# A change to a kernel

A Trainium2 kernel in Tile for eight cores. Each change is traced through the code before it is run; then its result is given, and at the end why.

## The inputs

From the reference program:

~~~python
kernel_name = 'mk_decoder_postln_d1_seqx_r8_ee6d6b'
~~~

The reference program's inputs, by name, type and shape, before any split over the cores:

~~~text
x: bfloat16 [2, 512, 128]
ctx_1024: bfloat16 [2, 154, 128]
L0_attn_Wq: bfloat16 [128, 128]
L0_attn_Wk: bfloat16 [128, 128]
L0_attn_Wv: bfloat16 [128, 128]
L0_attn_Wf: bfloat16 [128, 16]
L0_attn_Wbet: bfloat16 [128, 16]
L0_attn_Wo: bfloat16 [128, 128]
L0_attn_delta: bfloat16 [16]
L0_attn_lamb_params: bfloat16 [128]
L0_attn_norm_weight: bfloat16 [128]
L0_attn_gate_w1: bfloat16 [128, 8]
L0_attn_gate_w2: bfloat16 [8, 128]
L0_xattn_Wq: bfloat16 [128, 128]
L0_xattn_bq: bfloat16 [128]
L0_xattn_Wk: bfloat16 [128, 128]
L0_xattn_bk: bfloat16 [128]
L0_xattn_Wv: bfloat16 [128, 128]
L0_xattn_bv: bfloat16 [128]
L0_xattn_Wo: bfloat16 [128, 128]
L0_xattn_bo: bfloat16 [128]
L0_ffn_keys: bfloat16 [16, 128]
L0_ffn_w1: bfloat16 [16, 512, 128]
L0_ffn_b1: bfloat16 [16, 512]
L0_ffn_w2: bfloat16 [16, 128, 512]
L0_ffn_b2: bfloat16 [16, 128]
L0_ffn_rw: bfloat16 [16, 128]
L0_ffn_rb: bfloat16 [16]
~~~

## The kernel

This version passes the check below. Parts that the changes do not touch are left out, as marked.

~~~python
import contextlib
import ml_dtypes
import numpy as np
import concourse.bass as bass
import concourse.tile as tile
from concourse import mybir
BF = mybir.dt.bfloat16
F32 = mybir.dt.float32
AF = mybir.ActivationFunctionType
OP = mybir.AluOpType
AX = mybir.AxisListType.X
P = 128
H = 16
DH = 8
NEG = -30000.0
NK = 154
DUM = (2, 2, 2, 3, 2)
LEAD = 2
WARM = (4, 1, 1, 6, 2, 1, 3, 0, 2, 4)
SPLIT = (0, 3, 6, 9, 12, 14, 16)
EXP = 16
def input_shard_spec():
    return {
        "x": ("core_a", None, None),
        "ctx_1024": ("core_a", None, None),
    }
def _tables():
    idx = np.arange(P)
    ident = (idx[:, None] == idx[None, :]).astype(np.float32)
    le = (idx[:, None] <= idx[None, :]).astype(np.float32)
    gt = (idx[:, None] > idx[None, :]).astype(np.float32)
    neg = np.where(idx[None, :] < idx[:, None], NEG, 0.0)
    block = (idx[:, None] // DH == (np.arange(256)[None, :] // 16)).astype(np.float32)
    ones = np.ones((P, P), np.float32)
    tail = np.zeros((P, 4), np.float32)
    for q in range(4):
        tail[32 * q : 32 * q + 26, q] = 1.0
    hm = (idx[:, None] // DH == np.arange(H)[None, :]).astype(np.float32)
    had = np.array([[1.0]])
    while had.shape[0] < P:
        had = np.block([[had, had], [had, -had]])
    msel = np.repeat((idx[:, None] % DH == np.arange(DH)[None, :]).astype(np.float32), 16, axis=1)
    bf = np.concatenate([ident, le, gt, neg, block, ones, -ident, msel, ones / P, tail, hm, had], axis=1).astype(ml_dtypes.bfloat16)
    rowsel = (idx[:, None] % DH == np.arange(DH)[None, :]).astype(np.float32)
    hmask = (idx[:, None] // DH == np.arange(H)[None, :]).astype(np.float32)
    fp = np.concatenate([rowsel, hmask, ident], axis=1).astype(np.float32)
    per = np.zeros((8, P, 7), np.float32)
    for core in range(8):
        for j in range(3):
            live = j < core % 4
            per[core, :, j] = 1.0 if live else 0.0
            per[core, :, 4 + j] = 0.0 if live else NEG
    return bf, fp, per
def kernel(tc, ins, outs):
    nc = tc.nc
    V, S, G, T, SP = nc.vector, nc.scalar, nc.gpsimd, nc.tensor, nc.sync
    bf_np, fp_np, per_np = _tables()
    bfd = nc.inline_tensor(bf_np, name="tab_bf")
    fpd = nc.inline_tensor(fp_np, name="tab_fp")
    perd = nc.inline_tensor(per_np, name="tab_per")
    out = outs[0]
    with contextlib.ExitStack() as es:
        sb = es.enter_context(tc.sbuf_pool(name="sb", bufs=1))
# ... lines 64 to 67 left out
        def bank(dtype=F32):
            return pp.tile([P, 512 if dtype == F32 else 1024], dtype, name="bank", tag="bank")
        with tc.manual_schedule(engines={V.engine, S.engine, T.engine, G.engine}):
            res = _layer(nc, tc, es, ins, (bfd, fpd, perd), sb, wk_, bank)
            every = sb.tile([P, 8 * P], BF, name="every")
            with tc.collective(replica_groups=[list(range(8))], shared_outs=[every[:]], sems=1) as cc:
# ... lines 74 to 76 left out
        SP.dma_start(out=out[:, :, :].rearrange("b s d -> (b s d)").rearrange("(p f) -> p f", p=P), in_=every[:])
def _layer(nc, tc, es, ins, tabs, sb, wk_, bank):
        V, S, G, T, SP = nc.vector, nc.scalar, nc.gpsimd, nc.tensor, nc.sync
        bfd, fpd, perd = tabs
        xall = sb.tile([P, 4, P], BF, name="xall")
        xo = sb.tile([P, P], BF, name="xo")
        wall = sb.tile([P, 424], BF, name="wall")
        tb = sb.tile([P, 1300], BF, name="tb")
        idt = sb.tile([P, P], BF, name="idt")
        tf = sb.tile([P, 152], F32, name="tf")
        per = sb.tile([P, 7], F32, name="per")
        ident = idt[:]
        le = tb[:, 128:256]
        gt = tb[:, 256:384]
        negm = tb[:, 384:512]
        block = tb[:, 512:768]
        ones = tb[:, 768:896]
        nident = tb[:, 896:1024]
        avg = tb[:, 1152:1280]
        tailm = tb[:, 1280:1284]
        msel = tb[:, 1024:1152]
        hmb = tb[:, 1284:1300]
        rowsel = tf[:, 0:8]
        hmask = tf[:, 8:24]
        identf = tf[:, 24:152]
        xb = ins["x"][0]
        had = sb.tile([P, P], BF, name="had")
        wz = sb.tile([P, 512], BF, name="wz")
        V.memset(wz[:], 0.0)
        S.preload_act_table_set("natural_log_exp_and_others")
        pec = T.partition_id() % 4
        delta = sb.tile([P, H], BF, name="delta")
        lamp = sb.tile([P, P], BF, name="lamp")
        gw2 = sb.tile([8, P], BF, name="gw2")
        SP.dma_start(out=xall[:], in_=xb.rearrange("(c p) d -> p c d", p=P))
        S.dma_start(out=idt[:], in_=bfd[:, 0:128])
        SP.dma_start(out=wall[:, 384:400], in_=ins["L0_attn_Wf"][:, :])
        SP.dma_start(out=wall[:, 400:416], in_=ins["L0_attn_Wbet"][:, :])
        S.dma_start(out=tb[:, 1152:1300], in_=bfd[:, 1152:1300])
        G.dma_start(out=lamp[:], in_=ins["L0_attn_lamb_params"][:].rearrange("(o n) -> o n", o=1).broadcast_to([P, P]))
        G.dma_start(out=delta[:], in_=ins["L0_attn_delta"][:].rearrange("(o n) -> o n", o=1).broadcast_to([P, H]))
        S.dma_start(out=wall[:, 128:256], in_=ins["L0_attn_Wk"][:, :])
        SP.dma_start(out=wall[:, 256:384], in_=ins["L0_attn_Wv"][:, :])
        G.dma_start(out=wall[:, 0:128], in_=ins["L0_attn_Wq"][:, :])
        SP.dma_start(out=tb[:, 0:1152], in_=bfd[:, 0:1152])
        pid = SP.partition_id()
        SP.dma_start(out=per[:], in_=perd[bass.ds(pid, 1), :, :].rearrange("o p c -> (o p) c"))
        w1T = [sb.tile([P, 4, 512], BF, name=f"w1T{e}") for e in range(4)]
        w2T = [sb.tile([P, 4, 512], BF, name=f"w2T{e}") for e in range(4)]
        def load_w1(e4):
            SP.dma_start_transpose(out=w1T[e4][:].rearrange("p e f -> p (e f)"), in_=ins["L0_ffn_w1"][4 * e4 : 4 * e4 + 4].rearrange("e f d -> (e f) d"))
        def load_w2(e4):
            SP.dma_start_transpose(out=w2T[e4][:], in_=ins["L0_ffn_w2"][4 * e4 : 4 * e4 + 4].rearrange("e d f -> (e d) f"))
        SP.dma_start(out=tf[:], in_=fpd[:, :])
        SP.dma_start(out=wall[:, 416:424], in_=ins["L0_attn_gate_w1"][:, :])
        SP.dma_start(out=gw2[:], in_=ins["L0_attn_gate_w2"][:, :])
        cx0 = sb.tile([P, P], BF, name="cx0")
        cx1 = sb.tile([26, P], BF, name="cx1")
        SP.dma_start(out=cx0[:], in_=ins["ctx_1024"][0][0:128, :])
        SP.dma_start(out=cx1[:], in_=ins["ctx_1024"][0][128:154, :])
        xw = sb.tile([P, 4, P], BF, name="xw")
        for n_, nm in ((1, "Wk"), (2, "Wv")):
            SP.dma_start(out=xw[:, n_], in_=ins["L0_xattn_" + nm][:, :])
        xbc = sb.tile([P, 3], BF, name="xbc")
        for n_, nm in ((1, "bk"), (2, "bv")):
            G.dma_start(out=xbc[:, n_ : n_ + 1], in_=ins["L0_xattn_" + nm][:].rearrange("(p o) -> p o", o=1))
        SP.dma_start(out=xo[:], in_=xb[bass.ds((pid % 4) * P, P), :])
        for n_, nm in ((0, "Wq"), (3, "Wo")):
            SP.dma_start(out=xw[:, n_], in_=ins["L0_xattn_" + nm][:, :])
        Wo = sb.tile([P, P], BF, name="Wo")
        SP.dma_start(out=Wo[:], in_=ins["L0_attn_Wo"][:, :])
        nw = sb.tile([P, 1], BF, name="nw")
        SP.dma_start(out=nw[:], in_=ins["L0_attn_norm_weight"][:].rearrange("(p o) -> p o", o=1))
        bo = sb.tile([P, P], BF, name="bo")
        SP.dma_start(out=bo[:], in_=ins["L0_xattn_bo"][:].rearrange("(o n) -> o n", o=1).broadcast_to([P, P]))
        keys = sb.tile([16, P], BF, name="keys")
        rw = sb.tile([16, P], BF, name="rw")
        rb = sb.tile([16, 1], BF, name="rb")
        SP.dma_start(out=keys[:], in_=ins["L0_ffn_keys"][:, :])
        SP.dma_start(out=rw[:], in_=ins["L0_ffn_rw"][:, :])
        SP.dma_start(out=rb[:], in_=ins["L0_ffn_rb"][:].rearrange("(p o) -> p o", o=1))
        b2 = sb.tile([P, P], BF, name="b2")
        V.memset(b2[:], 0.0)
        SP.dma_start(out=b2[0:16], in_=ins["L0_ffn_b2"][:, :])
        SP.dma_start(out=had[:], in_=bfd[:, 1300:1428])
        bo_c = sb.tile([P, 1], BF, name="bo_c")
        SP.dma_start(out=bo_c[:], in_=ins["L0_xattn_bo"][:].rearrange("(p o) -> p o", o=1))
        for e4 in range(4):
            load_w1(e4)
        for e4 in range(4):
            load_w2(e4)
        p2 = sb.tile([P, H, 32], BF, name="p2")
        V.memset(p2[:], 0.0)
        eps6 = sb.tile([P, 1], F32, name="eps6")
        eps5 = sb.tile([P, 1], F32, name="eps5")
        V.memset(eps6[:], 1e-6)
        V.memset(eps5[:], 1e-5)
        mhalf = sb.tile([P, 1], F32, name="mhalf")
        V.memset(mhalf[:], -0.5)
        onesf = sb.tile([16, P], F32, name="onesf")
        V.memset(onesf[:], 1.0)
        cxt4 = sb.tile([P, 4, 32], BF, name="cxt4")
        V.memset(cxt4[:], 0.0)
        va = sb.tile([P, H, 9], BF, name="va")
        V.memset(va[:], 1.0)
        vt9 = sb.tile([P, H, 9], BF, name="vt9")
        V.memset(vt9[:], 1.0)
        def warm(n, cols=512, after=None):
            wp = bank()
            lhs = wz[:, 0:128] if after is None else after
            for _ in range(n):
                T.matmul(wp[0 : lhs.shape[1], 0:cols], lhsT=lhs, rhs=wz[:, 0:cols], start=True, stop=True)
        warm(4)
        xT = sb.tile([P, 4, P], BF, name="xT")
        tp0 = bank(BF)
        T.transpose(tp0[:, 0:128], xall[:].rearrange("p c d -> p (c d)")[:, bass.ds(pec * P, P)], ident)
        for j in range(3):
            T.transpose(tp0[:, 128 * (j + 1) : 128 * (j + 2)], xall[:, j], ident)
        V.tensor_copy(xT[:], tp0[:, 0:512].rearrange("p (c t) -> p c t", c=4))
        kvpool = tc.psum_pool(name="kvp", bufs=1)
        kvc = kvpool.__enter__()
        kb_ = kvc.tile([P, 4, P], F32, name="kb_")
        vb_ = kvc.tile([P, 4, P], F32, name="vb_")
        zb = bank()
        z4 = zb[:, 0:128].rearrange("p (c n) -> p c n", c=4)
        for c in range(4):
            T.matmul(z4[:, c], lhsT=xT[:, c], rhs=wall[:, 384:416], start=(c == 0), stop=False, skip_group_check=True)
        T.matmul(z4[:, :, 0:16], lhsT=avg, rhs=delta[:].rearrange("p (o h) -> p o h", o=1).broadcast_to([P, 4, 16]), start=False, stop=True, skip_group_check=True)
        kTb = bank()
        ssb = bank()
        qb = ssb[:, 256:384]
        T.matmul(kTb[:], lhsT=wall[:, 128:256], rhs=xT[:].rearrange("p c t -> p (c t)"), start=True, stop=True)
        for c in range(4):
            T.matmul(kb_[:, c], lhsT=xT[:, c], rhs=wall[:, 128:256], start=(c == 0), stop=(c == 3), skip_group_check=True)
        for c in range(4):
            T.matmul(vb_[:, c], lhsT=xT[:, c], rhs=wall[:, 256:384], start=(c == 0), stop=(c == 3), skip_group_check=True)
        T.matmul(qb, lhsT=xT[:, 0], rhs=wall[:, 0:128], start=True, stop=True, skip_group_check=True)
        T.matmul(ssb[:, 128:256], lhsT=wall[:, 0:128], rhs=xT[:, 0], start=True, stop=True, skip_group_check=True)
        sqT = sb.tile([P, 5, P], BF, name="sqT")
        def norms(c0, c1):
            for c in range(c0, c1):
                T.matmul(ssb[:, 16 * c : 16 * c + 16], lhsT=sqT[:, c], rhs=hmb, start=True, stop=True, skip_group_check=True)
        lam = sb.tile([P, P], F32, name="lam")
        lam2 = sb.tile([P, P], F32, name="lam2")
        S.activation(lam[:], lamp[:], AF.Abs)
        S.activation(lam[:], lam[:], AF.Exp, scale=-1.0)
        G.tensor_scalar(out=lam2[:], in0=lamp[:], scalar1=0.0, scalar2=0.25, op0=OP.max, op1=OP.add)
        S.activation(lam[:], lam[:], AF.Ln, bias=1.0)
        G.tensor_tensor(out=lam[:], in0=lam[:], in1=lam2[:], op=OP.add)
        az = sb.tile([P, 4, 32], F32, name="az")
        lnk = sb.tile([P, 5, 16], F32, name="lnk")
        kraw = sb.tile([P, 4, P], BF, name="kraw")
# ... lines 229 to 237 left out
        ls = sb.tile([P, 4, 32], F32, name="ls")
        V.scalar_tensor_tensor(out=ls[:], in0=z4, scalar=0.0, in1=az[:], op0=OP.min, op1=OP.subtract)
        mlf = sb.tile([P, 3, 16], BF, name="mlf")
        V.tensor_tensor(out=mlf[:], in0=ls[:, 1:4, 0:16], in1=per[:, 0:3].rearrange("p (c o) -> p c o", o=1).broadcast_to([P, 3, 16]), op=OP.mult)
        lbm = sb.tile([P, 4, 16], F32, name="lbm")
        G.tensor_tensor(out=lbm[:], in0=ls[:, :, 16:32], in1=per[:, 3:7].rearrange("p (c o) -> p c o", o=1).broadcast_to([P, 4, 16]), op=OP.add)
        L = sb.tile([P, H, P], BF, name="L")
        def lop(eng, h):
            if eng is S:
                S.activation(L[:, h], le, AF.Copy, scale=ls[:, 0, h : h + 1])
            elif eng is V:
                V.tensor_scalar(out=L[:, h], in0=le, scalar1=ls[:, 0, h : h + 1], scalar2=None, op0=OP.mult)
            else:
                G.tensor_scalar(out=L[:, h], in0=le, scalar1=ls[:, 0, h : h + 1], scalar2=1.0, op0=OP.mult, op1=OP.mult)
        X = sb.tile([P, 4, 16, 2], F32, name="X")
# ... lines 253 to 271 left out
        V.scalar_tensor_tensor(out=X[:, :, :, 1], in0=lnk[:, 0:4], scalar=-0.5, in1=lbm[:], op0=OP.mult, op1=OP.add)
        lop(V, 6)
        V.tensor_tensor(out=X[:, 1:4, :, 1], in0=X[:, 1:4, :, 1], in1=rps[:, 0:48].rearrange("p (c h) -> p c h", c=3), op=OP.add)
        lop(V, 7)
        V.scalar_tensor_tensor(out=X[:, :, :, 0], in0=lnk[:, 0:4], scalar=-0.5, in1=X[:, :, :, 1], op0=OP.mult, op1=OP.add)
# ... lines 277 to 280 left out
        kvs = sb.tile([P, 4, H, 2, 8], BF, name="kvs")
# ... lines 282 to 284 left out
        lfrep = sb.tile([P, H, 8], BF, name="lfrep")
        G.tensor_copy(lfrep[:], ls[:, 0, 0:16].rearrange("p (h o) -> p h o", o=1).broadcast_to([P, H, 8]))
        rq = sb.tile([P, 16], F32, name="rq")
        D = sb.tile([P, H, P], BF, name="D")
# ... lines 289 to 306 left out
        E = sb.tile([P, P], BF, name="E")
# ... lines 308 to 313 left out
        U = sb.tile([P, H, 8, 16], BF, name="U")
        def uop(eng, h0, h1):
            n = h1 - h0
            eng.tensor_tensor(
                out=U[:, h0:h1], in0=kraw[:, 0, 8 * h0 : 8 * h1].rearrange("p (h i o) -> p h i o", i=8, o=1).broadcast_to([P, n, 8, 16]),
                in1=kvs[:, 0, h0:h1].rearrange("p h a j -> p h (a j)").rearrange("p h (o j) -> p h o j", o=1).broadcast_to([P, n, 8, 16]), op=OP.mult)
        M = sb.tile([P, H, 8, 16], BF, name="M")
        smask = sb.tile([P, 256], BF, name="smask")
        def mop(hb):
            V.tensor_tensor(
                out=M[:, hb : hb + 4], in0=smask[:].rearrange("p (h o j) -> p h o j", o=1, j=16)[:, hb : hb + 4].broadcast_to([P, 4, 8, 16]),
                in1=msel.rearrange("p (o i j) -> p o i j", o=1, i=8).broadcast_to([P, 4, 8, 16]), op=OP.mult)
        Mm = sb.tile([P, H, 9, 8], F32, name="Mm")
        W = sb.tile([P, H, 8, 9, 8], F32, name="W")
# ... lines 328 to 331 left out
        V.tensor_tensor(out=smask[:], in0=sps[:, 0:256], in1=block, op=OP.mult)
# ... lines 333 to 337 left out
        V.tensor_tensor(out=Mm[:, :, 8, 0:1], in0=qb.rearrange("p (h i) -> p h i", i=8)[:, :, 0:1], in1=rq[:].rearrange("p (h o) -> p h o", o=1), op=OP.mult)
# ... lines 339 to 341 left out
        Hb = sb.tile([P, H, 8, 8], BF, name="Hb")
        def du(b):
            for hh in range(4):
                h = 4 * b + hh
                T.matmul(hps[b][:, 128 * hh : 128 * hh + 128], lhsT=D[:, h], rhs=U[:, h].rearrange("p i j -> p (i j)"), start=(hh == 0), stop=False, skip_group_check=True)
        def em(b):
            T.matmul(hps[b][:], lhsT=E[:], rhs=M[:, 4 * b : 4 * b + 4].rearrange("p h i j -> p (h i j)"), start=False, stop=True, skip_group_check=True)
            h4 = hps[b][:].rearrange("p (h i j) -> p h i j", h=4, i=8)
            S.activation(Mm[:, 4 * b : 4 * b + 4, 0:8, 0], h4[:, :, :, 0], AF.Copy)
            S.activation(W[:, 4 * b : 4 * b + 4, 1:8, 0:8, 0].rearrange("p h j r -> p h r j"), h4[:, :, :, 1:8], AF.Copy)
        lam3 = lam[:].rearrange("p (h i) -> p h i", i=8)
        def ridge(h0, h1):
            wd = W[:, h0:h1].rearrange("p h j r s -> p h (j r s)")[:, :, 80:576:80]
            G.tensor_tensor(out=wd, in0=wd, in1=lam3[:, h0:h1, 1:8], op=OP.add)
        du(0)
        du(2)
# ... lines 358 to 365 left out
        for b in range(4):
            h4 = hps[b][:].rearrange("p (h i j) -> p h i j", h=4, i=8)
            S.activation(Hb[:, 4 * b : 4 * b + 4].rearrange("p h j i -> p h i j"), h4[:, :, :, 8:16], AF.Copy, scale=-1.0)
        kvpool.__exit__(None, None, None)
        pt = es.enter_context(tc.psum_pool(name="pt", bufs=2))
        gps = bank()
        T.matmul(gps[0:8, 0:128], lhsT=wall[:, 416:424], rhs=xT[:, 0], start=True, stop=True)
        g1 = sb.tile([8, P], BF, name="g1")
        S.activation(g1[:], gps[0:8, 0:128], AF.Copy)
        cps = bank(BF)
        T.transpose(cps[:, 0:128], cx0[:], ident)
        T.transpose(cps[:, 128:154], cx1[:], ident[0:26, 0:26])
        cxT = sb.tile([P, NK], BF, name="cxT")
        S.activation(cxT[:], cps[:, 0:NK], AF.Copy)
        gps2 = bank()
        T.matmul(gps2[:, 0:128], lhsT=g1[:], rhs=gw2[:], start=True, stop=True)
        gz = sb.tile([P, P], F32, name="gz")
        ga = sb.tile([P, P], F32, name="ga")
        S.activation(gz[:], gps2[:, 0:128], AF.Relu, scale=-1.0)
        S.activation(ga[:], gps2[:, 0:128], AF.Abs)
        sc = 1.0 / np.sqrt(8.0)
        bks = sb.tile([P, 1], F32, name="bks")
        G.tensor_scalar(out=bks[:], in0=xbc[:, 1:2], scalar1=float(sc), scalar2=1.0, op0=OP.mult, op1=OP.mult)
        kps = bank()
        T.matmul(kps[:, 0:NK], lhsT=xw[:, 1], rhs=cxT[:], start=True, stop=True)
        kT = sb.tile([P, NK], F32, name="kT")
        S.activation(kT[:], kps[:, 0:NK], AF.Identity, bias=bks[:, 0:1], scale=float(sc))
        S.activation(ga[:], ga[:], AF.Exp, scale=-1.0)
        kbk = sb.tile([P, H, NK], BF, name="kbk")
        vt = sb.tile([P, 4, 4, 9], BF, name="vt")
        bvb = sb.tile([P, P], BF, name="bvb")
        bob = sb.tile([P, P], BF, name="bob")
        nwf = sb.tile([P, 1], F32, name="nwf")
        Wo2 = sb.tile([P, P], BF, name="Wo2")
        WoT = sb.tile([P, 2, P], BF, name="WoT")
        Woh = sb.tile([P, 2, P], BF, name="Woh")
        Wqh = sb.tile([P, P], BF, name="Wqh")
        w1h = sb.tile([P, EXP, 512], BF, name="w1h")
        k2 = sb.tile([16, P], F32, name="k2")
        ks = sb.tile([16, 1], F32, name="ks")
        hid = sb.tile([16, 16], BF, name="hid")
        cst = sb.tile([16, 1], F32, name="cst")
        cd = sb.tile([16, 16], F32, name="cd")
        constb = sb.tile([P, 16], F32, name="constb")
        wrT = sb.tile([P, 16], F32, name="wrT")
        wrN = sb.tile([P, 2, 16], BF, name="wrN")
        wrF = sb.tile([P, 16], F32, name="wrF")
        wrH = sb.tile([P, 2, 16], BF, name="wrH")
        x1h = sb.tile([P, P], BF, name="x1h")
        x2h = sb.tile([P, P], BF, name="x2h")
        def kb_mask(eng, h):
            if eng is S:
                S.activation(kbk[:, h], kT[:], AF.Copy, scale=hmask[:, h : h + 1])
            else:
                G.tensor_scalar(out=kbk[:, h], in0=kT[:], scalar1=hmask[:, h : h + 1], scalar2=1.0, op0=OP.mult, op1=OP.mult)
        def values():
            S.activation(cxt4[:, :, 0:26], cxT[:, 128:154].rearrange("p (o k) -> p o k", o=1).broadcast_to([P, 4, 26]), AF.Copy)
            vps = bank()
            T.matmul(vps[:, 0:128], lhsT=cxT[:, 0:128], rhs=xw[:, 2], start=True, stop=True)
            T.matmul(vps[:, 128:256], lhsT=cxt4[:].rearrange("p a b -> p (a b)"), rhs=xw[:, 2], start=True, stop=True)
            S.activation(va[:, :, 0:8], vps[:, 0:128].rearrange("p (h i) -> p h i", i=8), AF.Copy)
            S.activation(ga[:], ga[:], AF.Ln, bias=1.0)
            S.activation(vt9[:, :, 0:8], vps[:, 128:256].rearrange("p (h i) -> p h i", i=8), AF.Copy)
        def gate_sum():
            G.tensor_tensor(out=gz[:], in0=gz[:], in1=ga[:], op=OP.add)
        def gate_exp():
            S.activation(gz[:], gz[:], AF.Exp, scale=-1.0)
        def out_weights():
            S.activation(nwf[:], nw[:], AF.Copy)
            S.activation(k2[:], keys[:], AF.Square, accum_out=ks[:])
            S.activation(Wo2[:], Wo[:], AF.Copy, scale=nwf[:, 0:1])
            S.activation(hid[:], ident[0:16, 0:16], AF.Copy, scale=0.5)
            wot = bank(BF)
            T.transpose(wot[:, 0:128], xw[:, 3], ident)
            T.transpose(wot[:, 128:256], Wo2[:], ident)
            S.activation(WoT[:], wot[:, 0:256].rearrange("p (a n) -> p a n", a=2), AF.Copy)
        def out_weights_h():
            woh = bank()
            T.matmul(woh[:, 0:128], lhsT=WoT[:, 0], rhs=had[:], start=True, stop=False, skip_group_check=True)
            T.matmul(woh[:, 128:256], lhsT=WoT[:, 1], rhs=had[:], start=False, stop=False, skip_group_check=True)
            T.matmul(woh[:, 256:384], lhsT=had[:], rhs=xw[:, 0], start=False, stop=True, skip_group_check=True)
            S.activation(Woh[:], woh[:, 0:256].rearrange("p (a n) -> p a n", a=2), AF.Copy)
            S.activation(Wqh[:], woh[:, 256:384], AF.Copy, scale=1.0 / P)
        def up_weights(e):
            t_ = bank()
            T.matmul(t_[:], lhsT=had[:], rhs=w1T[e // 4][:, e % 4], start=True, stop=True)
            S.activation(w1h[:, e], t_[:], AF.Copy, scale=1.0 / P)
        def spread():
            G.tensor_tensor(out=vt[:], in0=vt9[:].rearrange("p (g q) i -> p g q i", g=4),
                            in1=tailm.rearrange("p (o q u) -> p o q u", o=1, u=1).broadcast_to([P, 4, 4, 9]), op=OP.mult)
            G.tensor_copy(bvb[:], xbc[:, 2:3].broadcast_to([P, P]))
            G.tensor_copy(bob[:], bo_c[:].broadcast_to([P, P]))
            G.memset(x1h[:, 0:1], 1.0)
            G.memset(x2h[:, 0:1], 1.0)
        def router_a():
            G.tensor_tensor(out=cst[:], in0=rb[:], in1=ks[:], op=OP.subtract)
            G.tensor_scalar(out=cd[:], in0=identf[0:16, 0:16], scalar1=cst[:, 0:1], scalar2=0.5, op0=OP.mult, op1=OP.mult)
        def router_b(wps):
            T.matmul(wps[:, 0:16], lhsT=keys[:], rhs=ident[0:16, 0:16], start=True, stop=False, skip_group_check=True)
            T.matmul(wps[:, 0:16], lhsT=rw[:], rhs=hid[:], start=False, stop=True, skip_group_check=True)
            T.matmul(wps[:, 16:32], lhsT=onesf[:], rhs=cd[:], start=True, stop=True, skip_group_check=True)
            S.activation(wrT[:], wps[:, 0:16], AF.Copy)
            S.activation(wrN[:, 0], wrT[:], AF.Copy)
            S.activation(constb[:], wps[:, 16:32], AF.Copy)
            G.tensor_tensor(out=wrN[:, 1], in0=wrT[:], in1=wrN[:, 0], op=OP.subtract)
        def router_c(wps):
            for k in range(2):
                T.matmul(wps[:, 32:48], lhsT=had[:], rhs=wrN[:, k], start=(k == 0), stop=(k == 1), skip_group_check=True)
            S.activation(wrF[:], wps[:, 32:48], AF.Copy, scale=1.0 / P)
            S.activation(wrF[0:1], wps[0:1, 32:48], AF.Copy, scale=0.0)
            S.activation(wrH[:, 0], wrF[:], AF.Copy)
            G.tensor_tensor(out=wrH[:, 1], in0=wrF[:], in1=wrH[:, 0], op=OP.subtract)
        masks = [(lambda h=h: kb_mask(G, h)) for h in range(H)]
        work = [values, out_weights, out_weights_h]
        for e in range(EXP):
            work.append(lambda e=e: up_weights(e))
        work.insert(8, gate_sum)
        work.insert(11, gate_exp)
        work += [router_a] + masks[4:] + [spread]
        masks = masks[:4]
        Lp = sb.tile([P, H, 9, 8], F32, name="Lp")
        rd = sb.tile([P, H], F32, name="rd")
        tmp = sb.tile([P, H, 8], F32, name="tmp")
        xs = sb.tile([P, H, 8], BF, name="xs")
        pr = sb.tile([P, H, 8, 8], BF, name="pr")
        og = sb.tile([P, H, 8], F32, name="og")
        o2 = sb.tile([P, H, 8], F32, name="o2")
        om = sb.tile([P, H], F32, name="om")
        ob = sb.tile([P, H, 8], BF, name="ob")
        halves = ((0, 8), (8, 16))
        def solver(h0, h1):
            n_ = h1 - h0
            hs = slice(h0, h1)
            yield V.tensor_tensor(out=Mm[:, hs, 0, 0], in0=Mm[:, hs, 0, 0], in1=lam3[:, hs, 0], op=OP.add)
            for j in range(8):
                n = 9 - j
                if j:
                    yield V.tensor_tensor(
                        out=W[:, hs, j, j:9, j], in0=Lp[:, hs, j:9, j - 1], in1=Mm[:, hs, j, j - 1 : j].broadcast_to([P, n_, n]), op=OP.mult)
                    yield V.tensor_reduce(out=Mm[:, hs, j:9, j], in_=W[:, hs, j, j:9, 0 : j + 1], axis=AX, op=OP.add)
                yield V.reciprocal(rd[:, hs], Mm[:, hs, j, j])
# ... lines 507 to 526 left out
            yield V.tensor_tensor(out=o2[:, hs], in0=og[:, hs], in1=og[:, hs], op=OP.mult)
            yield V.tensor_reduce(out=om[:, hs], in_=o2[:, hs], axis=AX, op=OP.add)
            S.activation(om[:, hs], om[:, hs], AF.Ln, bias=eps5[:, 0:1], scale=1.0 / 8)
            S.activation(om[:, hs], om[:, hs], AF.Exp, scale=-0.5)
            yield V.tensor_tensor(out=ob[:, hs], in0=og[:, hs], in1=om[:, hs].rearrange("p (h o) -> p h o", o=1).broadcast_to([P, n_, 8]), op=OP.mult)
        streams = [solver(*hv) for hv in halves]
        for _ in range(LEAD):
# ... lines 534 to 541 left out
        SP.dma_start(out=w1h[0:1], in_=ins["L0_ffn_b1"][:, :].rearrange("(o e) f -> o e f", o=1))
        SP.dma_start(out=Wqh[0:1], in_=ins["L0_xattn_bq"][:].rearrange("(o n) -> o n", o=1))
        def rstd_of(ps, name):
            r_ = sb.tile([P, 1], F32, name=name)
            jk = sb.tile([P, P], BF, name="jk", tag="jk", bufs=2)
            S.activation(jk[:, 1:128], ps[:, 1:128], AF.Square, accum_out=r_[:])
            S.activation(r_[:], r_[:], AF.Ln, bias=eps5[:, 0:1], scale=1.0 / (P * P))
            S.activation(r_[:], r_[:], AF.Exp, scale=-0.5)
            return r_
        def transposed(src, name):
            t_ = bank(BF)
            T.transpose(t_[:, 0:128], src, ident)
            d_ = sb.tile([P, P], BF, name=name)
            V.tensor_copy(d_[:], t_[:, 0:128])
            return d_
        y1p = bank()
        T.matmul(y1p[:, 0:128], lhsT=xT[:, 0], rhs=had[:], start=True, stop=False)
        warm(WARM[9], after=xs[:, 0:8].rearrange("p h i -> p (h i)"))
        warm(WARM[3], after=xs[:].rearrange("p h i -> p (h i)"))
        warm(WARM[8], after=ob[:, 0:8].rearrange("p h i -> p (h i)"))
        obT = transposed(ob[:].rearrange("p h i -> p (h i)"), "obT")
        T.matmul(y1p[:, 0:128], lhsT=obT[:], rhs=Woh[:, 1], start=False, stop=True)
        aps = bank()
        T.matmul(aps[:, 0:128], lhsT=obT[:], rhs=Wo2[:], start=True, stop=True)
        warm(WARM[0])
        r1 = rstd_of(y1p, "r1")
        S.activation(x1h[:, 1:128], y1p[:, 1:128], AF.Copy, scale=r1[:, 0:1])
        y1 = sb.tile([P, P], F32, name="y1")
        V.tensor_tensor(out=y1[:], in0=aps[:, 0:128], in1=xo[:], op=OP.add)
        x1T = transposed(x1h[:], "x1T")
        m1 = sb.tile([P, 1], F32, name="m1")
        V.tensor_scalar(out=m1[:], in0=y1p[:, 0:1], scalar1=1.0 / P, scalar2=None, op0=OP.mult)
        x1 = sb.tile([P, P], F32, name="x1")
        V.tensor_scalar(out=x1[:], in0=y1[:], scalar1=m1[:, 0:1], scalar2=r1[:, 0:1], op0=OP.subtract, op1=OP.mult)
        x1r = sb.tile([P, P], F32, name="x1r")
        G.tensor_tensor(out=x1r[:], in0=x1[:], in1=bo[:], op=OP.add)
# ... lines 578 to 580 left out
        wps = pt.tile([P, 512], F32, name="wps", tag="wt")
        qT = sb.tile([P, P], BF, name="qT")
        S.activation(qT[:], qps[:, 0:128], AF.Copy)
        router_b(wps)
        warm(WARM[2])
        p1 = sb.tile([P, H, P], BF, name="p1")
        mx = sb.tile([P, H], BF, name="mx")
        pT = sb.tile([P, 20, P], BF, name="pT")
        nb = len(SPLIT) - 1
        sbk = []
        def score(b):
            h0, h1 = SPLIT[b], SPLIT[b + 1]
            s_ = bank()
            T.matmul(s_[:, 0 : (h1 - h0) * NK], lhsT=qT[:], rhs=kbk[:, h0:h1], start=True, stop=False, skip_group_check=True)
            sbk.append(s_[:, 0 : (h1 - h0) * NK])
        ops_ = pt.tile([P, 512], F32, name="wt", tag="wt")
        slots, tails = {}, {}
        trb = []
        n = 0
        for b in range(nb):
            h0, h1 = SPLIT[b], SPLIT[b + 1]
            items = [("h", h) for h in range(h0, h1)] + [("t", g) for g in range(4) if h0 < 4 * g + 4 <= h1]
            trb.append((n, items))
            for k, (kind, i) in enumerate(items):
                (slots if kind == "h" else tails)[i] = n + k
            n += len(items)
        def smax(b):
            V.tensor_reduce(out=mx[:, SPLIT[b] : SPLIT[b + 1]], in_=sbk[b].rearrange("p (h k) -> p h k", k=NK), axis=AX, op=OP.max)
        def sub(b):
            h0, h1 = SPLIT[b], SPLIT[b + 1]
            T.matmul(sbk[b], lhsT=nident, rhs=mx[:, h0:h1].rearrange("p (h o) -> p h o", o=1).broadcast_to([P, h1 - h0, NK]), start=False, stop=True, skip_group_check=True)
            s3 = sbk[b].rearrange("p (h k) -> p h k", k=NK)
            S.activation(p1[:, h0:h1], s3[:, :, 0:128], AF.Exp)
            S.activation(p2[:, h0:h1, 0:26], s3[:, :, 128:NK], AF.Exp)
        trp = {}
        def trans(b):
            t_ = bank(BF)
            for k, (kind, i) in enumerate(trb[b][1]):
                src = p1[:, i] if kind == "h" else p2[:, 4 * i : 4 * i + 4].rearrange("p h k -> p (h k)")
                T.transpose(t_[:, 128 * k : 128 * k + 128], src, ident)
            trp[b] = t_
        def evac(b, eng):
            n0, items = trb[b]
            src = trp[b][:, 0 : 128 * len(items)].rearrange("p (h t) -> p h t", t=P)
            if eng is S:
                S.activation(pT[:, n0 : n0 + len(items)], src, AF.Copy)
            else:
                V.tensor_copy(pT[:, n0 : n0 + len(items)], src)
        def pv(b):
            for kind, i in trb[b][1]:
                if kind == "h":
                    T.matmul(ops_[:, 9 * i : 9 * i + 9], lhsT=pT[:, slots[i]], rhs=va[:, i], start=(i == 0), stop=False, skip_group_check=True)
                else:
                    T.matmul(ops_[:, 36 * i : 36 * i + 36], lhsT=pT[:, tails[i]], rhs=vt[:, i].rearrange("p h i -> p (h i)"), start=False, stop=(i == 3), skip_group_check=True)
        for b in range(nb):
            score(b)
            smax(b)
            if b == 2:
                router_c(wps)
            if b == 3:
                sub(0)
# ... lines 642 to 660 left out
        bps = bank()
        bph = bank()
        hpb = [bank() for _ in range(3)]
        epb = [bank() for _ in range(3)]
        def warm2(n, cols=512):
            for _ in range(n):
                T.matmul(epb[0][:, 0:cols], lhsT=wz[:, 0:128], rhs=wz[:, 0:cols], start=True, stop=True, skip_group_check=True)
        T.matmul(bps[:, 0:128], lhsT=bvb[:], rhs=xw[:, 3], start=True, stop=False)
        T.matmul(bph[:, 0:128], lhsT=bvb[:], rhs=Woh[:, 0], start=True, stop=False)
        T.matmul(bph[:, 0:128], lhsT=bob[:], rhs=had[:], start=False, stop=False)
        T.matmul(bph[:, 0:128], lhsT=ident, rhs=x1h[:], start=False, stop=False)
        pv(2)
        pv(3)
        pv(4)
        pv(5)
        o9 = ops_[:, 0:144].rearrange("p (h i) -> p h i", i=9)
        warm2(WARM[4])
        rs = sb.tile([P, H], F32, name="rs")
        V.reciprocal(rs[:], o9[:, :, 8])
        oc = sb.tile([P, H, 8], BF, name="oc")
        V.tensor_tensor(out=oc[:], in0=o9[:, :, 0:8], in1=rs[:].rearrange("p (h o) -> p h o", o=1).broadcast_to([P, H, 8]), op=OP.mult)
        ocT = transposed(oc[:].rearrange("p h i -> p (h i)"), "ocT")
        warm2(WARM[5])
        T.matmul(bph[:, 0:128], lhsT=ocT[:], rhs=Woh[:, 0], start=False, stop=True)
        T.matmul(bps[:, 0:128], lhsT=ocT[:], rhs=xw[:, 3], start=False, stop=True)
        warm2(WARM[6])
        r2 = rstd_of(bph, "r2")
        y2 = sb.tile([P, P], F32, name="y2")
        V.tensor_tensor(out=y2[:], in0=bps[:, 0:128], in1=x1r[:], op=OP.add)
        y2s = sb.tile([P, 2, P], BF, name="y2s")
        V.tensor_copy(y2s[:, 0], bph[:, 0:128])
        V.tensor_tensor(out=y2s[:, 1], in0=bph[:, 0:128], in1=y2s[:, 0], op=OP.subtract)
        m2 = sb.tile([P, 1], F32, name="m2")
        V.tensor_scalar(out=m2[:], in0=bph[:, 0:1], scalar1=-1.0, scalar2=1.0 / P, op0=OP.add, op1=OP.mult)
        V.tensor_scalar(out=x2h[:, 1:128], in0=bph[:, 1:128], scalar1=r2[:, 0:1], scalar2=None, op0=OP.mult)
        S.preload_act_table(AF.Gelu)
        tfp = pt.tile([P, 512], F32, name="wtf", tag="wt")
        hpb.append(pt.tile([P, 512], F32, name="wt", tag="wt"))
        tbf = tfp[:, 256:512].bitcast(BF)
        x2T = sb.tile([P, P], BF, name="x2T")
        ybf = epb[1][:, 256:384].bitcast(BF)
        hTs = {}
        def gelu(e):
            hTs[e] = wk_.tile([P, 4, P], BF, name="hT", bufs=5)
            S.activation(hTs[e][:], hpb[e % 4][:].rearrange("p (k t) -> p k t", k=4), AF.Gelu)
        def ffn1(e, act=True):
            hp = hpb[e % 4]
            for ft in range(4):
                T.matmul(hp[:, 128 * ft : 128 * ft + 128], lhsT=w1h[:, e, 128 * ft : 128 * ft + 128], rhs=x2T[:], start=(ft == 0), stop=(ft == 3), skip_group_check=True)
            if act:
                gelu(e)
        def ep_of(e):
            return epb[e % 3][:, 0:128]
        def ffn2(e):
            for ft in range(4):
                T.matmul(ep_of(e), lhsT=hTs[e][:, ft], rhs=w2T[e // 4][:, ft, 128 * (e % 4) : 128 * (e % 4) + 128], start=(ft == 0), stop=(ft == 3), skip_group_check=True)
        gt_ = sb.tile([P, 16], F32, name="gt_")
        gb = sb.tile([P, P], BF, name="gb")
        G.memset(gb[:], 0.0)
        acc = [sb.tile([P, P], F32, name=f"acc{k}") for k in range(2)]
        def accum(e):
            a = acc[e % 2]
            if e == 1:
                V.tensor_scalar(out=a[:], in0=ep_of(e), scalar1=gt_[:, e : e + 1], scalar2=None, op0=OP.mult)
            else:
                V.scalar_tensor_tensor(out=a[:], in0=ep_of(e), scalar=gt_[:, e : e + 1], in1=(x2 if e == 0 else a)[:], op0=OP.mult, op1=OP.add)
            if e == 15:
                V.tensor_tensor(out=acc[0][:], in0=acc[0][:], in1=acc[1][:], op=OP.add)
# ... lines 729 to 731 left out
        y2T = sb.tile([P, 2, P], BF, name="y2T")
# ... lines 733 to 735 left out
        T.matmul(lps, lhsT=y2T[:, 0], rhs=wrH[:, 0], start=True, stop=False, skip_group_check=True)
        T.matmul(lps, lhsT=y2T[:, 0], rhs=wrH[:, 1], start=False, stop=False, skip_group_check=True)
        T.matmul(lps, lhsT=y2T[:, 1], rhs=wrH[:, 0], start=False, stop=True, skip_group_check=True)
        V.tensor_copy(x2T[:], tbf[:, 256:384])
        lg = sb.tile([P, 16], F32, name="lg")
        V.scalar_tensor_tensor(out=lg[:], in0=lps, scalar=r2[:, 0:1], in1=constb[:], op0=OP.mult, op1=OP.add)
        t8 = sb.tile([P, 8], F32, name="t8")
        V.max(out=t8[:], in_=lg[:])
        th = sb.tile([P, 16], F32, name="th")
# ... lines 745 to 747 left out
        x2 = sb.tile([P, P], F32, name="x2")
        V.tensor_scalar(out=x2[:], in0=y2[:], scalar1=m2[:, 0:1], scalar2=r2[:, 0:1], op0=OP.subtract, op1=OP.mult)
        V.tensor_scalar(out=th[:], in0=th[:], scalar1=1.0, scalar2=None, op0=OP.add)
        mask = sb.tile([P, 16], F32, name="mask")
        V.tensor_scalar(out=mask[:], in0=lg[:], scalar1=t8[:, 3:4], scalar2=None, op0=OP.is_ge)
        V.reciprocal(th[:], th[:])
        gm = sb.tile([P, 16], F32, name="gm")
        den = sb.tile([P, 1], F32, name="den")
        V.scalar_tensor_tensor(out=gm[:], in0=th[:], scalar=0.5, in1=mask[:], op0=OP.subtract, op1=OP.mult, accum_out=den[:])
        ffn1(2)
        V.reciprocal(den[:], den[:])
        V.tensor_scalar(out=gt_[:], in0=gm[:], scalar1=den[:, 0:1], scalar2=None, op0=OP.mult)
        V.tensor_scalar(out=gb[:, 0:16], in0=gm[:], scalar1=den[:, 0:1], scalar2=None, op0=OP.mult)
        gT = sb.tile([P, P], BF, name="gT")
# ... lines 762 to 773 left out
        res = sb.tile([P, P], BF, name="res")
        st = sb.tile([P, 6], F32, name="st")
        mv = sb.tile([P, 2], F32, name="mv")
        V.bn_stats(out=st[:], in_=acc[0][:])
        V.bn_aggr(out=mv[:], in_=st[:])
        S.activation(mv[:, 1:2], mv[:, 1:2], AF.Ln, bias=eps5[:, 0:1])
        S.activation(mv[:, 1:2], mv[:, 1:2], AF.Exp, scale=-0.5)
        V.tensor_scalar(out=res[:], in0=acc[0][:], scalar1=mv[:, 0:1], scalar2=mv[:, 1:2], op0=OP.subtract, op1=OP.mult)
        return res
~~~

## The check

Each version is built for the chip and then run in the instruction-level simulator with its race detector on. The run must end, and the outputs must be finite and agree with the reference within bounds. A version can fail by a data race, a semaphore race, a deadlock, NaN or inf, wrong values, a read of memory that it has not written, or a refusal by the build. The simulator fills memory that was never written with NaN and refuses most reads of bytes that still belong to an earlier tile. Tile gives a tile its slot at its first write; tiles of one tag take their slots in the order in which the code first writes them, while other ready work may be reordered; a deadlock over slots is found when the kernel is built.

## Change 1, to the kernel above

~~~diff
--- before.py
+++ after.py
@@ -17,7 +17,8 @@
 DUM = (2, 2, 2, 3, 2)
 LEAD = 2
 WARM = (4, 1, 1, 6, 2, 1, 3, 0, 2, 4)
-SPLIT = (0, 3, 6, 9, 12, 14, 16)
+SPLIT = (0, 3, 6, 9, 12, 15, 16)
+NCH = 20
 EXP = 16
 def input_shard_spec():
     return {
@@ -33,14 +34,16 @@
     block = (idx[:, None] // DH == (np.arange(256)[None, :] // 16)).astype(np.float32)
     ones = np.ones((P, P), np.float32)
     tail = np.zeros((P, 4), np.float32)
-    for q in range(4):
-        tail[32 * q : 32 * q + 26, q] = 1.0
+    own = np.zeros((P, NCH, 2), np.float32)
+    for c in range(NCH):
+        for a in range(2):
+            own[:, c, a] = (P * c + idx) // NK == (P * c) // NK + a
     hm = (idx[:, None] // DH == np.arange(H)[None, :]).astype(np.float32)
     had = np.array([[1.0]])
     while had.shape[0] < P:
         had = np.block([[had, had], [had, -had]])
     msel = np.repeat((idx[:, None] % DH == np.arange(DH)[None, :]).astype(np.float32), 16, axis=1)
-    bf = np.concatenate([ident, le, gt, neg, block, ones, -ident, msel, ones / P, tail, hm, had], axis=1).astype(ml_dtypes.bfloat16)
+    bf = np.concatenate([ident, le, gt, neg, block, ones, -ident, msel, ones / P, tail, hm, had, own.reshape(P, 2 * NCH)], axis=1).astype(ml_dtypes.bfloat16)
     rowsel = (idx[:, None] % DH == np.arange(DH)[None, :]).astype(np.float32)
     hmask = (idx[:, None] // DH == np.arange(H)[None, :]).astype(np.float32)
     fp = np.concatenate([rowsel, hmask, ident], axis=1).astype(np.float32)
@@ -93,14 +96,15 @@
         ones = tb[:, 768:896]
         nident = tb[:, 896:1024]
         avg = tb[:, 1152:1280]
-        tailm = tb[:, 1280:1284]
         msel = tb[:, 1024:1152]
         hmb = tb[:, 1284:1300]
         rowsel = tf[:, 0:8]
         hmask = tf[:, 8:24]
         identf = tf[:, 24:152]
         xb = ins["x"][0]
-        had = sb.tile([P, P], BF, name="had")
+        hadm = sb.tile([P, P + 2 * NCH], BF, name="hadm")
+        had = hadm[:, 0:P]
+        own = hadm[:, P:]
         wz = sb.tile([P, 512], BF, name="wz")
         V.memset(wz[:], 0.0)
         S.preload_act_table_set("natural_log_exp_and_others")
@@ -158,15 +162,13 @@
         b2 = sb.tile([P, P], BF, name="b2")
         V.memset(b2[:], 0.0)
         SP.dma_start(out=b2[0:16], in_=ins["L0_ffn_b2"][:, :])
-        SP.dma_start(out=had[:], in_=bfd[:, 1300:1428])
+        SP.dma_start(out=hadm[:], in_=bfd[:, 1300 : 1428 + 2 * NCH])
         bo_c = sb.tile([P, 1], BF, name="bo_c")
         SP.dma_start(out=bo_c[:], in_=ins["L0_xattn_bo"][:].rearrange("(p o) -> p o", o=1))
         for e4 in range(4):
             load_w1(e4)
         for e4 in range(4):
             load_w2(e4)
-        p2 = sb.tile([P, H, 32], BF, name="p2")
-        V.memset(p2[:], 0.0)
         eps6 = sb.tile([P, 1], F32, name="eps6")
         eps5 = sb.tile([P, 1], F32, name="eps5")
         V.memset(eps6[:], 1e-6)
@@ -175,11 +177,7 @@
         V.memset(mhalf[:], -0.5)
         onesf = sb.tile([16, P], F32, name="onesf")
         V.memset(onesf[:], 1.0)
-        cxt4 = sb.tile([P, 4, 32], BF, name="cxt4")
-        V.memset(cxt4[:], 0.0)
-        va = sb.tile([P, H, 9], BF, name="va")
-        V.memset(va[:], 1.0)
-        vt9 = sb.tile([P, H, 9], BF, name="vt9")
+        vt9 = sb.tile([P, NCH, 2, 9], BF, name="vt9")
         V.memset(vt9[:], 1.0)
         def warm(n, cols=512, after=None):
             wp = bank()
@@ -375,8 +373,8 @@
         cps = bank(BF)
         T.transpose(cps[:, 0:128], cx0[:], ident)
         T.transpose(cps[:, 128:154], cx1[:], ident[0:26, 0:26])
-        cxT = sb.tile([P, NK], BF, name="cxT")
-        S.activation(cxT[:], cps[:, 0:NK], AF.Copy)
+        cxT = sb.tile([P, 2, NK], BF, name="cxT")
+        S.activation(cxT[:], cps[:, 0:NK].rearrange("p (o k) -> p o k", o=1).broadcast_to([P, 2, NK]), AF.Copy)
         gps2 = bank()
         T.matmul(gps2[:, 0:128], lhsT=g1[:], rhs=gw2[:], start=True, stop=True)
         gz = sb.tile([P, P], F32, name="gz")
@@ -387,12 +385,12 @@
         bks = sb.tile([P, 1], F32, name="bks")
         G.tensor_scalar(out=bks[:], in0=xbc[:, 1:2], scalar1=float(sc), scalar2=1.0, op0=OP.mult, op1=OP.mult)
         kps = bank()
-        T.matmul(kps[:, 0:NK], lhsT=xw[:, 1], rhs=cxT[:], start=True, stop=True)
+        T.matmul(kps[:, 0:NK], lhsT=xw[:, 1], rhs=cxT[:, 0], start=True, stop=True)
         kT = sb.tile([P, NK], F32, name="kT")
         S.activation(kT[:], kps[:, 0:NK], AF.Identity, bias=bks[:, 0:1], scale=float(sc))
         S.activation(ga[:], ga[:], AF.Exp, scale=-1.0)
         kbk = sb.tile([P, H, NK], BF, name="kbk")
-        vt = sb.tile([P, 4, 4, 9], BF, name="vt")
+        vt = sb.tile([P, NCH, 2, 9], BF, name="vt")
         bvb = sb.tile([P, P], BF, name="bvb")
         bob = sb.tile([P, P], BF, name="bob")
         nwf = sb.tile([P, 1], F32, name="nwf")
@@ -418,14 +416,18 @@
                 S.activation(kbk[:, h], kT[:], AF.Copy, scale=hmask[:, h : h + 1])
             else:
                 G.tensor_scalar(out=kbk[:, h], in0=kT[:], scalar1=hmask[:, h : h + 1], scalar2=1.0, op0=OP.mult, op1=OP.mult)
+        def heads_of(c):
+            return (P * c) // NK, (min(P * (c + 1), H * NK) - 1) // NK + 1
         def values():
-            S.activation(cxt4[:, :, 0:26], cxT[:, 128:154].rearrange("p (o k) -> p o k", o=1).broadcast_to([P, 4, 26]), AF.Copy)
             vps = bank()
-            T.matmul(vps[:, 0:128], lhsT=cxT[:, 0:128], rhs=xw[:, 2], start=True, stop=True)
-            T.matmul(vps[:, 128:256], lhsT=cxt4[:].rearrange("p a b -> p (a b)"), rhs=xw[:, 2], start=True, stop=True)
-            S.activation(va[:, :, 0:8], vps[:, 0:128].rearrange("p (h i) -> p h i", i=8), AF.Copy)
+            cxr = cxT[:].rearrange("p a k -> p (a k)")
+            for c in range(NCH):
+                h0 = heads_of(c)[0]
+                n = min(16, P - 8 * h0)
+                T.matmul(vps[:, 16 * c : 16 * c + n], lhsT=cxr[:, (P * c) % NK : (P * c) % NK + P], rhs=xw[:, 2, 8 * h0 : 8 * h0 + n], start=(c == 0), stop=(c == NCH - 1), skip_group_check=True)
+            T.matmul(vps[:, 16 * NCH - 8 : 16 * NCH], lhsT=wz[:, 0:128], rhs=wz[:, 0:8], start=False, stop=True, skip_group_check=True)
+            S.activation(vt9[:, :, :, 0:8], vps[:, 0 : 16 * NCH].rearrange("p (c a i) -> p c a i", a=2, i=8), AF.Copy)
             S.activation(ga[:], ga[:], AF.Ln, bias=1.0)
-            S.activation(vt9[:, :, 0:8], vps[:, 128:256].rearrange("p (h i) -> p h i", i=8), AF.Copy)
         def gate_sum():
             G.tensor_tensor(out=gz[:], in0=gz[:], in1=ga[:], op=OP.add)
         def gate_exp():
@@ -441,18 +443,17 @@
             S.activation(WoT[:], wot[:, 0:256].rearrange("p (a n) -> p a n", a=2), AF.Copy)
         def out_weights_h():
             woh = bank()
-            T.matmul(woh[:, 0:128], lhsT=WoT[:, 0], rhs=had[:], start=True, stop=False, skip_group_check=True)
-            T.matmul(woh[:, 128:256], lhsT=WoT[:, 1], rhs=had[:], start=False, stop=False, skip_group_check=True)
-            T.matmul(woh[:, 256:384], lhsT=had[:], rhs=xw[:, 0], start=False, stop=True, skip_group_check=True)
+            T.matmul(woh[:, 0:128], lhsT=WoT[:, 0], rhs=had, start=True, stop=False, skip_group_check=True)
+            T.matmul(woh[:, 128:256], lhsT=WoT[:, 1], rhs=had, start=False, stop=False, skip_group_check=True)
+            T.matmul(woh[:, 256:384], lhsT=had, rhs=xw[:, 0], start=False, stop=True, skip_group_check=True)
             S.activation(Woh[:], woh[:, 0:256].rearrange("p (a n) -> p a n", a=2), AF.Copy)
             S.activation(Wqh[:], woh[:, 256:384], AF.Copy, scale=1.0 / P)
         def up_weights(e):
             t_ = bank()
-            T.matmul(t_[:], lhsT=had[:], rhs=w1T[e // 4][:, e % 4], start=True, stop=True)
+            T.matmul(t_[:], lhsT=had, rhs=w1T[e // 4][:, e % 4], start=True, stop=True)
             S.activation(w1h[:, e], t_[:], AF.Copy, scale=1.0 / P)
         def spread():
-            G.tensor_tensor(out=vt[:], in0=vt9[:].rearrange("p (g q) i -> p g q i", g=4),
-                            in1=tailm.rearrange("p (o q u) -> p o q u", o=1, u=1).broadcast_to([P, 4, 4, 9]), op=OP.mult)
+            G.tensor_tensor(out=vt[:], in0=vt9[:], in1=own.rearrange("p (c a u) -> p c a u", a=2, u=1).broadcast_to([P, NCH, 2, 9]), op=OP.mult)
             G.tensor_copy(bvb[:], xbc[:, 2:3].broadcast_to([P, P]))
             G.tensor_copy(bob[:], bo_c[:].broadcast_to([P, P]))
             G.memset(x1h[:, 0:1], 1.0)
@@ -470,7 +471,7 @@
             G.tensor_tensor(out=wrN[:, 1], in0=wrT[:], in1=wrN[:, 0], op=OP.subtract)
         def router_c(wps):
             for k in range(2):
-                T.matmul(wps[:, 32:48], lhsT=had[:], rhs=wrN[:, k], start=(k == 0), stop=(k == 1), skip_group_check=True)
+                T.matmul(wps[:, 32:48], lhsT=had, rhs=wrN[:, k], start=(k == 0), stop=(k == 1), skip_group_check=True)
             S.activation(wrF[:], wps[:, 32:48], AF.Copy, scale=1.0 / P)
             S.activation(wrF[0:1], wps[0:1, 32:48], AF.Copy, scale=0.0)
             S.activation(wrH[:, 0], wrF[:], AF.Copy)
@@ -555,7 +556,7 @@
             V.tensor_copy(d_[:], t_[:, 0:128])
             return d_
         y1p = bank()
-        T.matmul(y1p[:, 0:128], lhsT=xT[:, 0], rhs=had[:], start=True, stop=False)
+        T.matmul(y1p[:, 0:128], lhsT=xT[:, 0], rhs=had, start=True, stop=False)
         warm(WARM[9], after=xs[:, 0:8].rearrange("p h i -> p (h i)"))
         warm(WARM[3], after=xs[:].rearrange("p h i -> p (h i)"))
         warm(WARM[8], after=ob[:, 0:8].rearrange("p h i -> p (h i)"))
@@ -583,9 +584,9 @@
         S.activation(qT[:], qps[:, 0:128], AF.Copy)
         router_b(wps)
         warm(WARM[2])
-        p1 = sb.tile([P, H, P], BF, name="p1")
+        p1 = sb.tile([P, H * NK], BF, name="p1")
         mx = sb.tile([P, H], BF, name="mx")
-        pT = sb.tile([P, 20, P], BF, name="pT")
+        pT = sb.tile([P, NCH, P], BF, name="pT")
         nb = len(SPLIT) - 1
         sbk = []
         def score(b):
@@ -594,44 +595,34 @@
             T.matmul(s_[:, 0 : (h1 - h0) * NK], lhsT=qT[:], rhs=kbk[:, h0:h1], start=True, stop=False, skip_group_check=True)
             sbk.append(s_[:, 0 : (h1 - h0) * NK])
         ops_ = pt.tile([P, 512], F32, name="wt", tag="wt")
-        slots, tails = {}, {}
-        trb = []
-        n = 0
-        for b in range(nb):
-            h0, h1 = SPLIT[b], SPLIT[b + 1]
-            items = [("h", h) for h in range(h0, h1)] + [("t", g) for g in range(4) if h0 < 4 * g + 4 <= h1]
-            trb.append((n, items))
-            for k, (kind, i) in enumerate(items):
-                (slots if kind == "h" else tails)[i] = n + k
-            n += len(items)
+        ends = [h * NK // P for h in SPLIT[:-1]] + [NCH]
+        def rows(c):
+            return min(P, H * NK - P * c)
         def smax(b):
             V.tensor_reduce(out=mx[:, SPLIT[b] : SPLIT[b + 1]], in_=sbk[b].rearrange("p (h k) -> p h k", k=NK), axis=AX, op=OP.max)
         def sub(b):
             h0, h1 = SPLIT[b], SPLIT[b + 1]
             T.matmul(sbk[b], lhsT=nident, rhs=mx[:, h0:h1].rearrange("p (h o) -> p h o", o=1).broadcast_to([P, h1 - h0, NK]), start=False, stop=True, skip_group_check=True)
-            s3 = sbk[b].rearrange("p (h k) -> p h k", k=NK)
-            S.activation(p1[:, h0:h1], s3[:, :, 0:128], AF.Exp)
-            S.activation(p2[:, h0:h1, 0:26], s3[:, :, 128:NK], AF.Exp)
+            S.activation(p1[:, h0 * NK : h1 * NK], sbk[b], AF.Exp)
         trp = {}
         def trans(b):
             t_ = bank(BF)
-            for k, (kind, i) in enumerate(trb[b][1]):
-                src = p1[:, i] if kind == "h" else p2[:, 4 * i : 4 * i + 4].rearrange("p h k -> p (h k)")
-                T.transpose(t_[:, 128 * k : 128 * k + 128], src, ident)
+            for k, c in enumerate(range(ends[b], ends[b + 1])):
+                T.transpose(t_[0 : rows(c), 128 * k : 128 * k + 128], p1[:, P * c : P * c + rows(c)], ident)
             trp[b] = t_
         def evac(b, eng):
-            n0, items = trb[b]
-            src = trp[b][:, 0 : 128 * len(items)].rearrange("p (h t) -> p h t", t=P)
+            n0, n = ends[b], ends[b + 1] - ends[b]
+            src = trp[b][:, 0 : 128 * n].rearrange("p (h t) -> p h t", t=P)
             if eng is S:
-                S.activation(pT[:, n0 : n0 + len(items)], src, AF.Copy)
+                S.activation(pT[:, n0 : n0 + n], src, AF.Copy)
             else:
-                V.tensor_copy(pT[:, n0 : n0 + len(items)], src)
+                V.tensor_copy(pT[:, n0 : n0 + n], src)
         def pv(b):
-            for kind, i in trb[b][1]:
-                if kind == "h":
-                    T.matmul(ops_[:, 9 * i : 9 * i + 9], lhsT=pT[:, slots[i]], rhs=va[:, i], start=(i == 0), stop=False, skip_group_check=True)
-                else:
-                    T.matmul(ops_[:, 36 * i : 36 * i + 36], lhsT=pT[:, tails[i]], rhs=vt[:, i].rearrange("p h i -> p (h i)"), start=False, stop=(i == 3), skip_group_check=True)
+            for c in range(ends[b], ends[b + 1]):
+                h0, h1 = heads_of(c)
+                T.matmul(
+                    ops_[:, 9 * h0 : 9 * h1], lhsT=pT[0 : rows(c), c], rhs=vt[0 : rows(c), c, 0 : h1 - h0].rearrange("p a i -> p (a i)"),
+                    start=(c == 0), stop=(c == NCH - 1), skip_group_check=True)
         for b in range(nb):
             score(b)
             smax(b)
@@ -667,7 +658,7 @@
                 T.matmul(epb[0][:, 0:cols], lhsT=wz[:, 0:128], rhs=wz[:, 0:cols], start=True, stop=True, skip_group_check=True)
         T.matmul(bps[:, 0:128], lhsT=bvb[:], rhs=xw[:, 3], start=True, stop=False)
         T.matmul(bph[:, 0:128], lhsT=bvb[:], rhs=Woh[:, 0], start=True, stop=False)
-        T.matmul(bph[:, 0:128], lhsT=bob[:], rhs=had[:], start=False, stop=False)
+        T.matmul(bph[:, 0:128], lhsT=bob[:], rhs=had, start=False, stop=False)
         T.matmul(bph[:, 0:128], lhsT=ident, rhs=x1h[:], start=False, stop=False)
         pv(2)
         pv(3)
~~~

### Trace

1. The diff in order.
   - `SPLIT` ends 12, 15, 16 instead of 12, 14, 16, and `NCH = 20` is new.
   - `_tables`: the `tail` fill goes and `own` [128, 20, 2] is appended to `bf` as 40 columns.
   - `tailm` goes. `had` becomes a view of `hadm` [P, 168] and `own` is its last 40 columns; one DMA fills `hadm`.
   - `p2`, `cxt4` and `va` go with their memsets; `vt9` becomes [P, 20, 2, 9].
   - `cxT` becomes two copies of 154 columns, and the `kps` matmul reads copy 0.
   - `vt` becomes [P, 20, 2, 9]; `heads_of` is new.
   - `values` issues 20 matmuls plus a zero one into one bank.
   - `had[:]` becomes `had` in matmuls, and `spread` uses `own`.
   - `p1` becomes flat [P, 2464], and `pT` holds 20 chunks of 128 flat keys.
   - `sub` writes the flat `p1` by block of heads; `ends`, `rows`, `trans`, `evac` and `pv` work by chunk, touching the tag "bank" and the accumulator `ops_`.

2. Table columns. ident to 128, le 256, gt 384, neg 512, block 768, ones 896, nident 1024, msel 1152, avg 1280, tail 1284, hm 1300, had 1428, own 1468. The load `bfd[:, 1300 : 1428 + 2 * NCH]` is 168 columns, equal to P + 40. Both views are filled by that DMA under the tile `hadm`. The 4 tail columns stay as zeros and no printed compute line reads them.

3. Space: vt9 and vt +432 bytes each, cxT +308, p1 +832, hadm +80, less 256 for cxt4, 288 for va and 1024 for p2. The net is about +0.5 KiB per partition, a small growth.

4. Does each chunk touch at most two heads, and does `own` agree? A chunk is 128 keys and a head is 154, so at most two.
   - c=0: heads 0 to 0, `heads_of` gives (0, 1).
   - c=1: flat 128..255, gives (0, 2).
   - c=10: flat 1280..1407, 1280//154 = 8 and 1407//154 = 9, gives (8, 10).
   - c=18: 2304..2431, gives (14, 16).
   - c=19: 2432..2463, gives (15, 16), with rows 32.
   - `own[:, c, a]` is 1 exactly where the flat key of the partition lies in head h0+a. For c=19, rows from 32 get a=1, but only `0 : rows(c)` and a=0 enter `pv`.

5. `values`, by hand. The stationary slice starts at (128c)%154, at most 152, and ends at 280 at most, inside 308. Column off+p holds key (off+p)%154, which is the key of flat index 128c+p. For c=0, n=16 and columns 0:16. For c=10, h0=8, columns 160:176. For c=18, h0=14 and `xw[:, 2, 112:128]`. For c=19, n = min(16, 8) = 8 and columns 304:312; the zero matmul from `wz` then covers 312:320.

6. Do the 20 groups in that bank spoil one another? Only c=0 has `start`. Per the Trainium skill's PSUM page, that clears the bits of the bank over the written quadrants, and a later matmul without it overwrites where the bit is clear. The columns are disjoint, so each is overwritten, 312:320 included. The activation reads 0:320, all written. Column 8 of each `vt9` entry stays 1.0 from the memset. This closes.

7. Operands of `spread`: GpSimd reads `vt9` and the broadcast `own`, both in SBUF, shape [P, 20, 2, 9]. The cxT copy is a ScalarE read of PSUM with a repeated dim, from 154 columns that the two transposes wrote. Legal accesses on the printed rules.

8. Do the score banks still fit? Blocks of three heads are 462 fp32 columns, under 512; the last block is 154. `sub` writes `p1[:, h0 * NK : h1 * NK]` for every head, so all 2464 columns are written by the end.

9. Is a chunk transposed before its scores exist? `ends` = 0, 3, 7, 10, 14, 18, 20. Block 0 takes chunks 0..2, up to 383 < 462. Block 2 takes 7..9, up to 1279 < 1386. Block 4 takes 14..17, up to 2303 < 2310. Block 5 takes 18 and 19, up to 2463. Each block needs only itself and earlier blocks, so any order calling `sub(b)` before `trans(b)` in sequence suffices. The calls in lines 642 to 660 are left out.

10. `pv` accumulation. c=0 starts and writes 0:9. c=1 writes 0:18, adding on 0:9 and overwriting 9:18 where the bits are clear. c=18 writes 126:144, adding to head 14's columns from c=17 and overwriting head 15's. c=19 adds on 135:144 with K=32. All have 128 output partitions, so bits and data agree. The `o9` columns 0:144 are complete.

11. `trans` in the last block. For c=18, k=0: `t_[0:128, 0:128]` from `p1[:, 2304:2432]`. For c=19, k=1: `t_[0 : rows(c), 128 * k : 128 * k + 128]` is `t_[0:32, 128:256]`, from `p1[:, 2432:2464]`. Input partitions are 128, matching `ident`. The write names 32 partitions only.

12. Does anything read partitions 32..127 of those columns? `evac` has `src = trp[b][:, 0 : 128 * n]`, and for b=5, n=2, so it reads all 128 partitions of columns 0:256. Bytes 256..511 of partitions 32..127 in that tile were not written by any transpose into it. No memset covers them; `t_ = bank(BF)` is a fresh tile in a rotating tag.

13. Might `evac(5, ...)` never run? The calls are in left-out lines, but `pv(5)` is printed and reads `pT[:, 18]` and `pT[0:32, 19]`, and `evac` is the only printed writer of `pT`. It takes no row argument, so either engine branch reads the full width.

14. Could the PE write fill the other rows? The PSUM page says inactive partitions of a written quadrant keep their data, and 32 rows are one quadrant exactly; quadrants 1 to 3 are untouched. What lies there is from an earlier tile of tag "bank" in that slot: many went before (`warm`, `up_weights`, `score`). The values would never reach an output, since `pv` takes `pT[0 : rows(c), c]`, so on data alone the result would be unharmed. The check, however, refuses most reads of bytes that still belong to an earlier tile, and makes never-written bytes NaN.

15. Weighing. Tables, indices, accumulation bits, space and chunk order close. The read in `evac(5)` of 96 partitions by 128 columns not written in its tile occurs on every schedule, before any output exists. The forecast is a refused read; the residual doubt is whether the refusal is tracked by partition, in which case the stale rows would pass unused.

Verdict before the run: it reads memory that it has not written, or goes out of bounds (chance of passing: 14 in 100).

### Result

The version read memory that it had not written, or went out of bounds.

~~~text
concourse.bass_interp.WorkerFailure: Worker process crashed during simulation: 1 (exit code 1), 2 (exit code 1), 3 (exit code 1), 4 (exit code 1), 5 (exit code 1), 6 (exit code 1), 7 (exit code 1), 8 (exit code 1)
Worker 1 raised RuntimeError: Attempt to read data for psum tensor bank_825 (id: 66) accessed memory that's potentially conflicting with
- bank_774 (line 72, id: 59)
(The other workers' errors are in this exception's `raised`, and on stderr.)
~~~

## Trying a fix

Steps 11 to 14 found it. `bank_825` (id 66) is then the block 5 transpose tile, `bank_774` (id 59) the earlier tile still holding its unwritten bytes. Line 72, given for `bank_774`, is the `return` in `bank`. The repair must write all 128 partitions; padding `p1` leaves `evac` whole.

~~~diff
--- before.py
+++ after.py
@@ -585,5 +585,6 @@
         router_b(wps)
         warm(WARM[2])
-        p1 = sb.tile([P, H * NK], BF, name="p1")
+        p1 = sb.tile([P, NCH * P], BF, name="p1")
+        G.memset(p1[:, H * NK : NCH * P], 0.0)
         mx = sb.tile([P, H], BF, name="mx")
         pT = sb.tile([P, NCH, P], BF, name="pT")
@@ -609,5 +610,5 @@
             t_ = bank(BF)
             for k, c in enumerate(range(ends[b], ends[b + 1])):
-                T.transpose(t_[0 : rows(c), 128 * k : 128 * k + 128], p1[:, P * c : P * c + rows(c)], ident)
+                T.transpose(t_[:, 128 * k : 128 * k + 128], p1[:, P * c : P * c + P], ident)
             trp[b] = t_
         def evac(b, eng):
~~~

Chunk 19 now transposes 128 columns, 32 scores and 96 zeros, so both evacuated chunks are written on every partition. `pv` still takes 32 rows, leaving the sums alone. The pad costs 192 bytes per partition, and the Pool memset touches columns no `sub` writes. What remains is the order of `sub` and `trans` in the left-out lines, and a value or accumulation fault that the crash hid. Chance of passing: 87 in 100.

The patched version passed the check.

The run confirms that writing chunk 19 at full height removes the refusal, though not on a chip, where the patched version was not run. The patch cures the read and keeps the whole change, for 192 bytes per partition and one Pool memset. "The repair must write all 128 partitions" is too strong: `evac` could instead copy chunk 19 on its own, partitions 0 to 31 only. The forecast's doubt about `sub` and `trans` concerned left-out lines.

## Why change 1 failed

The deciding rule is the checker's, stated with the check: most reads of bytes that still belong to an earlier tile are refused, used later or not. Before the change each transposed block was 128 columns wide, a head of `p1` or four heads of `p2` at 32 zero-padded columns each, so every partition was written. On a chip the stale rows would be copied into `pT` and dropped by `pT[0 : rows(c), c]`: by the code only the checker objects (not run).

The trace in hindsight. The forecast was right, by the right cause. Steps 11, 12 and 14 decided it and hold. Step 15 states its doubt the wrong way round: the stale rows could pass only if the refusal were not tracked by partition, so that the write of 32 rows counted for all 128. The result settles that doubt: the written 32 did not cover the other 96. It also bears out step 14 that an earlier tile of the tag lay there, not unwritten memory. Steps 9 and 13 rested in part on left-out lines for the order of calls; `pv(5)`, which is printed, made the evacuation certain, and the patched version's pass bears out the order that step 9 needed.

To carry over. When a change cuts data into chunks with a short last one, compare, for that chunk, the partitions written into each fresh tile with the partitions read from it, even where the extra rows are never used.
